# A change to a kernel

A Trainium2 kernel in raw Bass. Each change is traced through the code before it is run; then its result is given, and at the end why.

## The inputs

From the reference program:

~~~python
kernel_name = 'mk_xattn_ffn_d1_seqx_r4_45d182'
~~~

The reference program's inputs, by name, type and shape:

~~~text
x: float32 [32, 128, 256]
ctx_2048: float32 [32, 128, 512]
mask_BxS2_fk1: float32 [32, 128]
L0_xattn_W_src: float32 [512, 512]
L0_xattn_b_src: float32 [512]
L0_xattn_W_tgt: float32 [256, 256]
L0_xattn_b_tgt: float32 [256]
L0_xattn_W_out: float32 [256, 512]
L0_xattn_b_out: float32 [256]
L0_ffn_w1_w: float32 [1024, 256]
L0_ffn_w1_s: float32 [1024]
L0_ffn_w2_w: float32 [1024, 256]
L0_ffn_w2_s: float32 [1024]
L0_ffn_h1_w: float32 [1024, 1024]
L0_ffn_h1_s: float32 [1024]
L0_ffn_h2_w: float32 [1024, 1024]
L0_ffn_h2_s: float32 [1024]
L0_ffn_w3_w: float32 [256, 1024]
L0_ffn_w3_s: float32 [256]
~~~

## The kernel

This version passes the check below. Parts that the changes do not touch are left out, as marked.

~~~python
import numpy as np
import concourse.bass as bass
from concourse import mybir
from contextlib import ExitStack
F32, F32R, I32 = mybir.dt.float32, mybir.dt.float32r, mybir.dt.int32
U16, BF16 = mybir.dt.uint16, mybir.dt.bfloat16
ALU, ACT, AX = mybir.AluOpType, mybir.ActivationFunctionType, mybir.AxisListType
P = 128
B, D, DC, HID = 32, 256, 512, 1024
HEADS, DH = 8, 32
NB = 2
T = NB * P
TILES = B // NB
KD, KC, KH = D // P, DC // P, HID // P
ROWS = P // DH
SCALE = 1.0 / float(np.sqrt(DH))
EPS = 1e-5
CH = 1024
CHUNKS = 2 * KD + 2 * KH + KH * D // CH
EARLY = 2 * KD
WARM = 8
PAD = 8
MASKED = -3.0e38
PER = dict(
# ... lines 25 to 28 left out
    scores_done=1, masked=2, max_ready=2, negmax_ready=2, exp_ready=2, recip=2, probs_ready=2,
    pb_ready=2, p_written=16, p_loaded=64, av_done=2, upd_ready=2,
    o_done=2, x1_ready=2, stats2=4, veps2=2, rstd2=2, xn2_ready=2, x2t_done=2, x2hi_ready=2, x2_ready=2,
    gate_done=4, up_done=4, sil_ready=8, g_ready=8, mid_done=8, gelu_ready=16,
    hi_ready=12, h_ready=12, out_done=2, scaled=1, y_ready=2, stored=16,
)
def program(nc, x, ctxT, mask_row, mask_col, wsT, wvT, wtT, woT, first_rows, second_rows, x_mask_1, w1T, w2T, h1T, h2T,
            w3T, out):
    st = ExitStack()
    with st:
        def sb(name, shape, dt=F32):
            return st.enter_context(nc.sbuf_tensor(name, shape, dt))
        def with_raw(name, k, m):
            at_byte = -(-nc.sbuf_base // 32) * 32
            rounded = sb(name, [P, k, m], F32R)
            return rounded, nc.alloc_sbuf_tensor_at(name + "_raw", [P, k, m], F32, offset=at_byte)
        W1, W1_raw = with_raw("W1", KD, HID)
        W2, W2_raw = with_raw("W2", KD, HID)
# ... lines 47 to 49 left out
        WK, WV = sb("WK", [P, KC, D]), sb("WV", [P, KC, D])
        WQ, WO = sb("WQ", [P, KD, D]), sb("WO", [P, 2 * KD, D])
        NC = 2 * KD + NB + 4 * KH
# ... lines 53 to 62 left out
        look_out = sb("look_out", [P, 2, CH], BF16)
        xt2 = nc.alloc_sbuf_tensor_at("xt2", [P, ROWS, KD, NB, DH], F32, offset=at_byte)
        x2T = nc.alloc_sbuf_tensor_at("x2T", [P, ROWS, KD, NB, DH], F32, offset=at_byte + CH * 2)
        flag = sb("flag", [1, 2], I32)
        x_in, xb, cT = sb("x_in", [P, NB, D]), sb("xb", [P, NB, D]), sb("cT", [P, KC, T])
# ... lines 68 to 74 left out
        vb, v = sb("vb", [P, NB, D]), sb("v", [P, NB, D])
        pr = [sb(f"pr{j}", [P, ROWS, KD, P]) for j in range(NB)]
        mx, nmx, den, rden = (sb(n, [P, NB, HEADS]) for n in ("mx", "nmx", "den", "rden"))
        pb = [sb(f"pb{j}", [P, ROWS, HEADS * DH]) for j in range(NB)]
        upd = sb("upd", [P, NB, KD, P])
        p_dram = [nc.dram_tensor(f"p_dram{j}", (ROWS, P, HEADS * DH), F32, kind="Internal").ap() for j in range(NB)]
        pT = [pr[j][:].rearrange("p r c s -> p (r c s)").rearrange("p (t h b) -> p t h b", t=ROWS, h=HEADS)
              for j in range(NB)]
        x_dram = nc.dram_tensor("x_dram", (ROWS, P, KD * NB * DH), F32, kind="Internal").ap()
        x2_dram = nc.dram_tensor("x2_dram", (ROWS, P, KD * NB * DH), F32, kind="Internal").ap()
        def turned(buf):
            return buf[:].rearrange("p c t -> p (c t)").rearrange("p (a c j i) -> p a c j i", a=ROWS, c=KD, j=NB)
        x1, res, xn2 = sb("x1", [P, NB, D]), sb("res", [P, NB, D]), sb("xn2", [P, NB, D])
        sb("pad", [P, PAD])
        x2h, x2l = sb("x2h", [P, KD, T], F32R), sb("x2l", [P, KD, T], F32R)
        hAh, hAl = sb("hAh", [P, KH, T], F32R), sb("hAl", [P, KH, T], F32R)
        hBh, tile1_home = with_raw("hBh", KH, T)
        hBl = sb("hBl", [P, KH, T], F32R)
        g, sil = sb("g", [P, 2, 2, T]), sb("sil", [P, 4, T])
        y = sb("y", [P, NB, D])
        xt = sb("xt", [P, ROWS, KD, NB, DH])
        cT_1 = tile1_home[:, 0:KC, :]
        x_in_1 = tile1_home[:, KC:KC + NB * D // T, :]
        mrow_1 = tile1_home[:, KC + NB * D // T, :]
        def cT_of(a):
            return cT_1 if isinstance(a, int) and a == 1 else cT[:]
        def x_of(a):
            return x_in_1 if isinstance(a, int) and a == 1 else x_in[:]
        def mrow_of(a):
            return mrow_1 if isinstance(a, int) and a == 1 else mrow
        F = [st.enter_context(nc.psum_tensor(f"F{i}", [P, 2, T], F32)) for i in range(2)]
        G = [st.enter_context(nc.psum_tensor(f"G{i}", [P, 2 * T], F32)) for i in range(2)]
        S = st.enter_context(nc.psum_tensor("S", [P, ROWS, NB, KD, P], F32))
        def s_bank(r):
            return S[:, r].rearrange("p j c s -> p (j c s)")
        def f_bank(i):
            return F[i][:].rearrange("p h t -> p (h t)")
        p_banks = [[s_bank(0), s_bank(1)], [f_bank(0), s_bank(1)]]
        tail_banks = [s_bank(2), s_bank(3)]
        o_banks = [G[0][:], s_bank(0)]
        def xt_bank(a):
            return f_bank(0) if isinstance(a, int) and a == 1 else G[0][:]
        def q_bank(a):
            return s_bank(1) if isinstance(a, int) and a == 1 else G[0][:]
        def k_part(a, c):
            return s_bank(c)[:, 0:T] if isinstance(a, int) and a == 0 else G[1][:, c * T:(c + 1) * T]
        def q_part(a, c):
            return f_bank(1)[:, 0:T] if isinstance(a, int) and a == 0 and c == 1 else q_bank(a)[:, c * T:(c + 1) * T]
        def v_bank(a):
            return f_bank(a) if isinstance(a, int) and a < 2 else G[1][:]
        def gate_banks(q):
            if q % 2:
                return F[0][:], F[1][:]
            return G[0][:].rearrange("p (h t) -> p h t", h=2), G[1][:].rearrange("p (h t) -> p h t", h=2)
        def mid_bank(f, q):
            if q in (6, 10) and isinstance(f, int) and (f == TILES - 1 or f in (0, TILES - 2) and q == 6):
                return G[0][:].rearrange("p (h t) -> p h t", h=2)
            if q == 8 and isinstance(f, int) and f == 0:
                return G[0][:].rearrange("p (h t) -> p h t", h=2)
            return F[q % 2][:]
        def o_bank(a, j):
            if isinstance(a, int) and a == 1:
                return F[0][:, 0, :] if j else G[1][:, 0:D]
            return G[1][:, j * D:(j + 1) * D]
        def sem(name):
            return st.enter_context(nc.semaphore(name))
        x_loaded = sem("x_loaded")
        x_loaded_1 = sem("x_loaded_1")
        ctx_loaded = sem("ctx_loaded")
        ctx_loaded_1 = sem("ctx_loaded_1")
        mrow_loaded = sem("mrow_loaded")
        mcol_loaded = sem("mcol_loaded")
        xn_ready = sem("xn_ready")
        xt_ready = sem("xt_ready")
        x_written = sem("x_written")
        xT_loaded = sem("xT_loaded")
        xt2_ready = sem("xt2_ready")
        x2_written = sem("x2_written")
        x2T_loaded = sem("x2T_loaded")
        mask_bias_ready = sem("mask_bias_ready")
        stats1 = sem("stats1")
        veps1 = sem("veps1")
        rstd1 = sem("rstd1")
        xb_ready = sem("xb_ready")
        res_ready = sem("res_ready")
        xt_done = sem("xt_done")
        k_done = sem("k_done")
        q_done = sem("q_done")
        v_done = sem("v_done")
        xnT_ready = sem("xnT_ready")
        xnO_ready = sem("xnO_ready")
        kT_ready = sem("kT_ready")
        qT_ready = sem("qT_ready")
        vb_ready = sem("vb_ready")
        v_ready = sem("v_ready")
        scores_done = sem("scores_done")
        masked = sem("masked")
        max_ready = sem("max_ready")
        negmax_ready = sem("negmax_ready")
        exp_ready = sem("exp_ready")
        recip = sem("recip")
        probs_ready = sem("probs_ready")
        q_first_done = sem("q_first_done")
        first_masked = sem("first_masked")
        first_max = sem("first_max")
        first_negmax = sem("first_negmax")
        first_exp = sem("first_exp")
        first_recip = sem("first_recip")
        first_probs = sem("first_probs")
        pt_done = sem("pt_done")
        ptA_ready = sem("ptA_ready")
        ptV_ready = sem("ptV_ready")
        pb_ready = sem("pb_ready")
        p_written = [sem(f"p_written{j}") for j in range(NB)]
        p_loaded = [sem(f"p_loaded{j}") for j in range(NB)]
        av_done = sem("av_done")
        upd_ready = sem("upd_ready")
        o_done = sem("o_done")
        x1_ready = sem("x1_ready")
        stats2 = sem("stats2")
        veps2 = sem("veps2")
        rstd2 = sem("rstd2")
        xn2_ready = sem("xn2_ready")
        x2t_done = sem("x2t_done")
        x2hi_ready = sem("x2hi_ready")
        x2_ready = sem("x2_ready")
        gate_done = sem("gate_done")
        up_done = sem("up_done")
        sil_ready = sem("sil_ready")
        g_ready = sem("g_ready")
        mid_done = sem("mid_done")
        gelu_ready = sem("gelu_ready")
        hi_ready = sem("hi_ready")
        h_ready = sem("h_ready")
# ... lines 209 to 231 left out
        def at(name, tile, k):
            value = tile * PER[name] + k
            return max(value, 0) if isinstance(value, int) else value
        big = ((w1T, W1_raw, W1), (w2T, W2_raw, W2), (h1T, H1_raw, H1), (h2T, H2_raw, H2), (w3T, W3_raw, W3))
        chunks = [(src[:, k:k + CH // W.shape[2], :], raw[:, k:k + CH // W.shape[2], :], W[:, k:k + CH // W.shape[2], :])
# ... lines 237 to 240 left out
        def wait_x(engine, a):
            if isinstance(a, int) and a == 1:
                engine.wait_ge(x_loaded_1, 16)
            else:
                engine.wait_ge(x_loaded, 16 if isinstance(a, int) and a == 0 else at("x_loaded", a - 1, 16))
# ... lines 246 to 253 left out
        def wait_mrow(engine, a):
            if isinstance(a, int) and a == 0:
                engine.wait_ge(firsts_loaded, 16)
            elif isinstance(a, int) and a == 1:
                engine.wait_ge(x_loaded_1, 16)
            else:
                engine.wait_ge(mrow_loaded, at("mrow_loaded", a - 2, 16))
        def low_halves(n):
            return chunks[n][1].bitcast(U16).rearrange("p k (m two) -> p (k m) two", two=2)[:, :, 0]
        block = st.enter_context(nc.Block())
        @block.sync
        def _(sp):
            def load_ctx(m):
                sp.wait_ge(v_done, at("v_done", m - 1, 1))
                sp.dma_start(cT[:], ctxT[bass.ds(m, 1)].rearrange("o p n -> (o p) n")).then_inc(ctx_loaded, 16)
            def load_mask_row(m):
                last = 0 if isinstance(m, int) and m == 2 else m - 1
                sp.wait_ge(kT_ready, at("kT_ready", last, 2))
                sp.wait_ge(qT_ready, at("qT_ready", last, 2))
                sp.wait_ge(mask_bias_ready, at("mask_bias_ready", last, 1))
                sp.dma_start(mrow, mask_row[bass.ds(m, 1)].broadcast_to([P, T])).then_inc(mrow_loaded, 16)
            def load_mask_col(m):
                sp.wait_ge(v_ready, at("v_ready", m - 1, 2))
                sp.dma_start(mcol[:], mask_col[bass.ds(m, 1)].rearrange("o p n -> (o p) n")).then_inc(mcol_loaded, 16)
            def load_x(m):
                last = 0 if isinstance(m, int) and m == 2 else m - 1
                sp.wait_ge(xn_ready, at("xn_ready", last, 2))
                sp.wait_ge(xb_ready, at("xb_ready", last, 2))
                sp.dma_start(x_in[:], x[bass.ds(m, 1)].rearrange("o p n -> (o p) n")).then_inc(x_loaded, 16)
            def write_p(a, j):
                sp.wait_ge(pb_ready, at("pb_ready", a - 1, j + 1))
                sp.dma_start(p_dram[j].rearrange("s p n -> p s n"), pb[j][:]).then_inc(p_written[j], 16)
            def read_p(a, j):
                sp.wait_ge(p_written[j], at("p_written", a - 1, 16))
                for s in range(ROWS):
                    sp.dma_start(pr[j][s * DH:(s + 1) * DH].rearrange("p r c s -> p (r c s)").rearrange("p (t n) -> p t n", t=ROWS),
                                 p_dram[j][s].rearrange("(t a) n -> a t n", a=DH)).then_inc(p_loaded[j], 16)
            def turn_x(m):
                sp.wait_ge(xt_ready, at("xt_ready", m - 3, 2))
# ... lines 293 to 298 left out
                for q in range(ROWS):
                    sp.dma_start(xnT[q * DH:(q + 1) * DH].rearrange("p c t -> p (c t)").rearrange("p (a n) -> p a n", a=ROWS),
                                 x_dram[q].rearrange("(a b) n -> b a n", b=DH)).then_inc(xT_loaded, 16)
            def turn_x2(a):
                sp.wait_ge(xt2_ready, at("xt2_ready", a - 1, 2))
# ... lines 304 to 308 left out
                for q in range(ROWS):
                    sp.dma_start(x2T[q * DH:(q + 1) * DH].rearrange("p a c j i -> p a (c j i)"),
                                 x2_dram[q].rearrange("(a b) n -> b a n", b=DH)).then_inc(x2T_loaded, 16)
            def store(f):
                for j in range(NB):
                    sp.wait_ge(y_ready, at("y_ready", f, j + 1))
                    sp.dma_start(out[bass.ds(f * NB + j, 1)].rearrange("o p n -> (o p) n"),
                                 y[:, j, :]).then_inc(stored[j], 16)
# ... lines 317 to 333 left out
            def load_chunks(ns):
                for n in ns:
                    src, raw, _ = chunks[n]
                    sp.dma_start(raw, src).then_inc(chunk_loaded[n], 16)
# ... lines 338 to 390 left out
        def _(pe):
# ... lines 392 to 403 left out
            def project_k_0(ks):
                for k in ks:
                    pe.wait_ge(k_step_loaded[k], 32)
                    for c in range(KD):
                        ins = mm(k_part(0, c), WK[:, k, c * P:(c + 1) * P], cT[:, k, :], start=k == 0, stop=k == KC - 1)
                        if k == KC - 1:
                            ins.then_inc(k_done, 1)
# ... lines 411 to 420 left out
            def project_q(a, cs=range(KD), ks=range(KD)):
# ... lines 422 to 430 left out
                for c in cs:
                    to = q_part(a, c)
                    for k in ks:
                        if by_dma:
                            ins = mm(to.rearrange("p (j a i) -> p j a i", j=NB, a=ROWS), WQ[:, k, c * P:(c + 1) * P],
                                     turned(xnT)[:, :, k].rearrange("p a j i -> p j a i"), start=k == 0, stop=k == KD - 1)
                        else:
                            ins = mm(to, WQ[:, k, c * P:(c + 1) * P], xnT[:, k, :], start=k == 0, stop=k == KD - 1)
                    if c == 0 and isinstance(a, int) and a == 0:
                        ins.then_inc(q_first_done, 1)
                if cs[-1] == KD - 1 and ks[-1] == KD - 1:
                    ins.then_inc(q_done, 1)
            def project_v(a, js=range(NB)):
                pe.wait_ge(wv_loaded, 16)
                wait_ctx(pe, a)
                if isinstance(a, int) and a == 1:
                    pe.wait_ge(qT_ready, at("qT_ready", 0, 2))
                elif not isinstance(a, int) or a > 1:
                    pe.wait_ge(kT_ready, at("kT_ready", a, 2))
                for j in js:
                    for k in range(KC):
                        ins = mm(v_bank(a)[:, j * D:(j + 1) * D], cT_of(a)[:, k, j * P:(j + 1) * P], WV[:, k, :],
                                 start=k == 0, stop=k == KC - 1)
                if js[-1] == NB - 1:
                    ins.then_inc(v_done, 1)
            def scores(a):
# ... lines 457 to 459 left out
                    pe.wait_ge(qT_ready, at("qT_ready", 1, 2))
                for c in range(KD):
                    pe.wait_ge(kT_ready, at("kT_ready", a, c + 1))
                    pe.wait_ge(qT_ready, at("qT_ready", a, c + 1))
                    for j in range(NB):
                        for r in range(ROWS):
                            rows = slice(r * DH, (r + 1) * DH)
                            ins = mm(S[:, r, j, c, :], qT[rows, c, j * P:(j + 1) * P],
                                     kT[rows, c, j * P:(j + 1) * P], start=True, stop=True)
                ins.then_inc(scores_done, 1)
            def transpose_p_0(j, halves):
                for half in halves:
                    if j == 0:
                        pe.wait_ge(probs_ready, at("probs_ready", 0, 1))
                        pe.wait_ge(masked, at("masked", 0, 2))
                    else:
                        pe.wait_ge(v_ready, at("v_ready", 0, 2))
                        pe.wait_ge(ptV_ready, 1)
                        if half == 0:
                            pe.wait_ge(first_probs, 1)
                        else:
                            pe.wait_ge(probs_ready, at("probs_ready", 0, 2))
                    for c in range(KD):
                        for r in (2 * half, 2 * half + 1):
                            ins = nc.tensor.transpose(p_banks[j][c][:, r * P:(r + 1) * P], pr[j][:, r, c, :], ident[:])
                        if half == 1:
                            ins.then_inc(pt_done, 1)
            def attend_0(j):
                pe.wait_ge(v_ready, at("v_ready", 0, 2))
                pe.wait_ge(ptA_ready, j + 1)
                pe.wait_ge(ptV_ready, j + 1)
                for c in range(KD):
                    for r in range(ROWS):
                        h = c * ROWS + r
                        ins = mm(tail_banks[j][r * DH:(r + 1) * DH, c * P:(c + 1) * P], v[:, j, h * DH:(h + 1) * DH],
                                 pr[j][:, r, c, :], start=True, stop=True)
                ins.then_inc(av_done, 1)
            def out_proj_x_0(j):
                pe.wait_ge(xnO_ready, at("xnO_ready", 0, 1))
                pe.wait_ge(wo_loaded, 16)
                if j == 0:
                    pe.wait_ge(qT_ready, at("qT_ready", 0, 2))
                else:
                    pe.wait_ge(ptA_ready, 1)
                for k in range(KD):
                    mm(o_banks[j][:, 0:D], xnO[:, k, j * P:(j + 1) * P], WO[:, k, :], start=k == 0, stop=False)
            def out_proj_u_0(j):
                pe.wait_ge(upd_ready, at("upd_ready", 0, j + 1))
                for k in range(KD):
                    ins = mm(o_banks[j][:, 0:D], upd[:, j, k, :], WO[:, KD + k, :], start=False, stop=k == KD - 1)
                ins.then_inc(o_done, 1)
            def transpose_x2_0(j):
                pe.wait_ge(xn2_ready, at("xn2_ready", 0, j + 1))
                for c in range(KD):
                    ins = nc.tensor.transpose(tail_banks[j][:, c * P:(c + 1) * P], xn2[:, j, c * P:(c + 1) * P], ident[:])
                ins.then_inc(x2t_done, 1)
            def attend(a):
                pe.wait_ge(v_ready, at("v_ready", a, 2))
                if isinstance(a, int) and a in (1, TILES - 1):
                    pe.wait_ge(gelu_ready, at("gelu_ready", a - 1, 6))
                else:
                    pe.wait_ge(qT_ready, at("qT_ready", a + 1, 2))
                for j in range(NB):
                    pe.wait_ge(p_loaded[j], at("p_loaded", a - 1, 64))
                    for c in range(KD):
                        for r in range(ROWS):
                            h = c * ROWS + r
                            to = G[0][r * DH:(r + 1) * DH, (j * KD + c) * P:(j * KD + c + 1) * P]
                            ins = mm(to.rearrange("p (t b) -> p t b", t=ROWS), v[:, j, h * DH:(h + 1) * DH],
                                     pT[j][:, :, r * KD + c, :], start=True, stop=True)
                ins.then_inc(av_done, 2)
            def out_proj(a):
                pe.wait_ge(xnO_ready, at("xnO_ready", a, 1))
                pe.wait_ge(wo_loaded, 16)
                if isinstance(a, int) and a == TILES - 1:
                    pe.wait_ge(g_ready, at("g_ready", a - 1, KH))
                else:
                    pe.wait_ge(vb_ready, at("vb_ready", a + 1, 1))
                for j in range(NB):
                    for k in range(2 * KD):
                        if j == 0 and k == KD:
                            pe.wait_ge(upd_ready, at("upd_ready", a, 2))
                        lhsT = xnO[:, k, j * P:(j + 1) * P] if k < KD else upd[:, j, k - KD, :]
                        ins = mm(G[1][:, j * D:(j + 1) * D], lhsT, WO[:, k, :], start=k == 0, stop=k == 2 * KD - 1)
                ins.then_inc(o_done, 2)
            def out_proj_x(a):
                pe.wait_ge(xnO_ready, at("xnO_ready", a, 1))
                pe.wait_ge(wo_loaded, 16)
                pe.wait_ge(vb_ready, at("vb_ready", a + 1, 1))
                pe.wait_ge(gelu_ready, at("gelu_ready", a - 1, 2))
                for j in range(NB):
                    for k in range(KD):
                        mm(o_bank(a, j), xnO[:, k, j * P:(j + 1) * P], WO[:, k, :], start=k == 0, stop=False)
            def out_proj_u(a):
                pe.wait_ge(upd_ready, at("upd_ready", a, 2))
                for j in range(NB):
                    for k in range(KD):
                        ins = mm(o_bank(a, j), upd[:, j, k, :], WO[:, KD + k, :], start=False, stop=k == KD - 1)
                ins.then_inc(o_done, 2)
            def part_product(bank, W, k, cols, part, first, last, general):
                if general:
                    return mm(bank, W[1][:, k, cols], part[:, k, :].bitcast(F32), start=first, stop=last)
                return mm(bank, W[0][:, k, cols], part[:, k, :], start=first, stop=last)
            def ffn_group(bank, W, cols, hi, lo, general, ready=None):
                kk = W[0].shape[1]
                for k in range(kk):
                    if ready is not None:
                        ready(k)
                    part_product(bank, W, k, cols, hi, k == 0, False, general)
                    ins = part_product(bank, W, k, cols, lo, False, k == kk - 1, general)
                return ins
            def gate_up(f, q, general):
                gate_bank, up_bank = gate_banks(q)
                pe.wait_ge(x2_ready, at("x2_ready", f, 2))
                if q == 1 and isinstance(f, int) and f == 0:
                    pe.wait_ge(xnT_ready, at("xnT_ready", 1, 1))
                elif q == 1:
                    pe.wait_ge(scaled[0], at("scaled", f - 1, 1))
                elif q > 1:
                    pe.wait_ge(sil_ready, at("sil_ready", f, 2 * q - 2))
                for h in range(2):
                    cols = slice((2 * q + h) * P, (2 * q + h + 1) * P)
                    ins = ffn_group(gate_bank[:, h, :], (W1, W1_raw), cols, x2h, x2l, general)
                ins.then_inc(gate_done, 1)
                if q == 0 and isinstance(f, int) and f == 0:
                    pe.wait_ge(kT_ready, at("kT_ready", 1, 2))
                elif q == 1 and isinstance(f, int) and f == 0:
                    pe.wait_ge(vb_ready, at("vb_ready", 1, 1))
                elif q == 1:
                    pe.wait_ge(scaled[1], at("scaled", f - 1, 1))
                elif q > 1:
                    pe.wait_ge(g_ready, at("g_ready", f, 2 * q - 2))
                for h in range(2):
                    cols = slice((2 * q + h) * P, (2 * q + h + 1) * P)
                    ins = ffn_group(up_bank[:, h, :], (W2, W2_raw), cols, x2h, x2l, general)
                ins.then_inc(up_done, 1)
            def middle_bank(f, q):
                if q == 4:
                    pe.wait_ge(sil_ready, at("sil_ready", f, KH))
                elif q == 5:
                    pe.wait_ge(g_ready, at("g_ready", f, KH))
                    if isinstance(f, int) and f == 0:
                        pe.wait_ge(vb_ready, at("vb_ready", 1, 1))
                elif q == 6 and isinstance(f, int) and f == 0:
                    pe.wait_ge(qT_ready, at("qT_ready", 2, 2))
                elif q == 6 and isinstance(f, int) and f >= TILES - 2:
                    pe.wait_ge(sil_ready, at("sil_ready", f, KH - 2))
                elif q == 7 and isinstance(f, int) and (f == 0 or f >= TILES - 2):
                    pe.wait_ge(gelu_ready, at("gelu_ready", f, 4))
                elif q == 8 and isinstance(f, int) and f == 0:
                    pe.wait_ge(upd_ready, at("upd_ready", 1, 2))
                elif q == 8 and isinstance(f, int) and f >= TILES - 2:
                    pe.wait_ge(gelu_ready, at("gelu_ready", f, 2))
                elif q == 10 and isinstance(f, int) and f == 0:
                    pe.wait_ge(gelu_ready, at("gelu_ready", f, 10))
                    pe.wait_ge(x1_ready, at("x1_ready", 1, 2))
                elif q == 10 and isinstance(f, int) and f == TILES - 1:
                    pe.wait_ge(gelu_ready, at("gelu_ready", f, 6))
                else:
                    pe.wait_ge(gelu_ready, at("gelu_ready", f, 2 * (q - 5)))
            def middle_steps(f, q, half, ks, general):
                W, hi, lo = ((H1, H1_raw), hAh, hAl) if q < 8 else ((H2, H2_raw), hBh, hBl)
                m = 2 * (q % 4) + half
                for k in ks:
                    if m == 0 and k % 2 == 0:
                        pe.wait_ge(h_ready, at("h_ready", f, q - 4 + k // 2 + 1))
                    cols = slice(m * P, (m + 1) * P)
                    part_product(mid_bank(f, q)[:, half, :], W, k, cols, hi, k == 0, False, general)
                    ins = part_product(mid_bank(f, q)[:, half, :], W, k, cols, lo, False, k == KH - 1, general)
                if half and ks[-1] == KH - 1:
                    ins.then_inc(mid_done, 1)
            def middle(f, q, half, general):
                if half == 0 and q in (4, 8) and isinstance(f, int) and f == 0:
                    pe.wait_ge(chunk_cast, EARLY + (q // 4) * KH)
                    if q == 8 and general:
                        pe.wait_ge(raw_loaded, 112)
                if half == 0:
                    middle_bank(f, q)
                middle_steps(f, q, half, range(KH), general)
            def middle_three(f, q, general):
                three = (q, q + 1, q + 2)
                for ks in (range(4), (4, 5), (6, 7)):
                    for i in three:
                        if ks[0] == 0:
                            middle_bank(f, i)
                        middle_steps(f, i, 0, ks, general)
                for i in three:
                    middle_steps(f, i, 1, range(KH), general)
            def ffn_out(f, general):
                if isinstance(f, int) and f == 0:
                    pe.wait_ge(chunk_cast, CHUNKS)
                order = ((0, range(6)), (1, range(6)), (0, (6, 7)), (1, (6, 7)))
                if isinstance(f, int) and f == TILES - 1:
                    order = ((0, range(6)), (1, range(4)), (0, (6, 7)), (1, range(4, KH)))
                for j, ks in order:
                    if ks[0] == 0:
                        pe.wait_ge(gelu_ready, at("gelu_ready", f, 14 + 2 * j))
                    for k in ks:
                        if j == 0 and k % 2 == 0:
                            pe.wait_ge(h_ready, at("h_ready", f, 8 + k // 2 + 1))
                        for q, h in enumerate((hAh, hAl)):
                            first, last = k == 0 and q == 0, k == KH - 1 and q == 1
                            lhsT = h[:, k, j * P:(j + 1) * P]
                            if general:
                                ins = mm(F[j][:, 0, :], lhsT.bitcast(F32), W3_raw[:, k, :], start=first, stop=last)
                            else:
                                ins = mm(F[j][:, 0, :], lhsT, W3[:, k, :], start=first, stop=last)
                    if ks[-1] == KH - 1:
                        ins.then_inc(out_done, 1)
            def gates_part(f, a, n, general):
                first = isinstance(f, int) and f == 0
                for q in range(4):
                    gate_up(f, q, general)
                    if first and q == 0:
                        scores(1)
                if n is not None:
                    if first:
                        transposes_x(2)
                    project_k(n, 0)
                    project_k(n, 1)
                    project_q(n)
                    project_v(n)
            def middle_part(f, a, n, general):
                first = isinstance(f, int) and f == 0
                first_scores = isinstance(f, int) and f in (0, TILES - 3)
                ends = isinstance(f, int) and f >= TILES - 2
                for q in range(4, 12):
                    if q == 8 and first:
                        out_proj_x(a)
                    if q == 8 and first_scores:
                        scores(n)
                    if q == 8 and a is not None:
                        attend(a)
                    if q == 8 and n is not None and not first_scores:
                        scores(n)
                    if q == 8 and first:
                        out_proj_u(a)
                    elif q == 8 and a is not None:
                        out_proj(a)
                    if ends and q < 7 or a is None and q in (8, 9, 10):
                        if q % 4 == 0:
                            middle_three(f, q, general)
                    else:
                        for half in range(2):
                            middle(f, q, half, general)
                ffn_out(f, general)
            def first_attention():
                project_v(1, [0])
                transpose_p_0(0, (0, 1))
                out_proj_x_0(0)
                transpose_p_0(1, (0,))
                attend_0(0)
                transpose_p_0(1, (1,))
                out_proj_u_0(0)
                out_proj_x_0(1)
                attend_0(1)
                transposes_x(1)
                out_proj_u_0(1)
                project_v(1, [1])
                transpose_x2_0(0)
                project_q(1, [0], [0])
                transpose_x2_0(1)
                project_q(1, [0], [1])
                project_q(1, [1])
            def tiles(general):
                middle_part(0, 1, 2, general)
                with pe.Fori(1, TILES - 3) as i:
                    gates_part(i, i + 1, i + 2, general)
                    middle_part(i, i + 1, i + 2, general)
                gates_part(TILES - 3, TILES - 2, TILES - 1, general)
                middle_part(TILES - 3, TILES - 2, TILES - 1, general)
                gates_part(TILES - 2, TILES - 1, None, general)
                middle_part(TILES - 2, TILES - 1, None, general)
                gates_part(TILES - 1, None, None, general)
                middle_part(TILES - 1, None, None, general)
            pe.wait_ge(cleared, 1)
            for _ in range(WARM):
                mm(F[0][:, 0, 0:P], upd[:, 0, 0, :], upd[:, 0, 0, :], start=True, stop=True)
            project_k_0((0, 1))
            pe.wait_ge(consts_ready, 4)
            transposes_x(0)
            project_k_0((2, 3))
            project_q(0)
            scores(0)
            project_v(0)
            project_k(1, 0)
            project_k(1, 1)
            first_attention()
            pe.wait_ge(flag_ready, 1)
# ... lines 749 to 765 left out
        def _(act):
            fn = nc.scalar.activation
            def silu(f, q):
                gate_bank, _ = gate_banks(q)
                for p in (2 * q, 2 * q + 1):
# ... lines 771 to 773 left out
                    if isinstance(f, int) and (f or p > 3):
                        act.wait_ge(g_ready, at("g_ready", f, max(p - 3, 0)))
                    fn(sil[:, p % 4, :], gate_bank[:, p % 2, :], ACT.Silu, scale=scols[:, p:p + 1]).then_inc(sil_ready, 1)
            def gelu(f, q):
                act.wait_ge(h_ready, at("h_ready", f, q - 1))
                act.wait_ge(mid_done, at("mid_done", f, q - 3))
                for m in (0, 1):
                    col = KH + 2 * q + m
                    fn(g[:, q % 2, m, :], mid_bank(f, q)[:, m, :], ACT.Gelu,
                       scale=scols[:, col:col + 1]).then_inc(gelu_ready, 1)
            def copy_xnT(a):
                act.wait_ge(xt_done, at("xt_done", a, 1))
                act.wait_ge(q_done, at("q_done", a - 1, 1))
                act.wait_ge(xnO_ready, at("xnO_ready", a - 1, 1))
                fn(xnT[:].rearrange("p c t -> p (c t)"), xt_bank(a), ACT.Copy).then_inc(xnT_ready, 1)
            def keep_xnT(a):
                if isinstance(a, int) and a < 3:
                    act.wait_ge(xnT_ready, at("xnT_ready", a, 1))
                else:
                    act.wait_ge(xT_loaded, at("xT_loaded", a - 3, 64))
                act.wait_ge(o_done, at("o_done", a - 1, 2))
                if isinstance(a, int) and a < 3:
                    fn(xnO[:], xnT[:], ACT.Copy).then_inc(xnO_ready, 1)
                else:
                    for k in range(KD):
                        ins = fn(xnO[:, k, :].rearrange("p (j a i) -> p a j i", j=NB, a=ROWS), turned(xnT)[:, :, k], ACT.Copy)
                    ins.then_inc(xnO_ready, 1)
            def exps(a, j):
                act.wait_ge(negmax_ready, at("negmax_ready", a, j + 1))
                for r in range(ROWS):
                    for c in range(KD):
                        h = r * KD + c
                        ins = fn(pr[j][:, r, c, :], pr[j][:, r, c, :], ACT.Exp, bias=nmx[:, j, h:h + 1],
                                 scale=SCALE, accum_out=den[:, j, h:h + 1])
                ins.then_inc(exp_ready, 1)
            def exps_0(j):
                for r in range(ROWS):
                    if r == 0:
                        act.wait_ge(first_negmax, j + 1)
                    elif r == 2:
                        act.wait_ge(negmax_ready, at("negmax_ready", 0, j + 1))
                    for c in range(KD):
                        h = r * KD + c
                        ins = fn(pr[j][:, r, c, :], pr[j][:, r, c, :], ACT.Exp, bias=nmx[:, j, h:h + 1],
                                 scale=SCALE, accum_out=den[:, j, h:h + 1])
                    if r == 1:
                        ins.then_inc(first_exp, 1)
                ins.then_inc(exp_ready, 1)
            def scale_v(a):
                act.wait_ge(vb_ready, at("vb_ready", a, 1))
                act.wait_ge(mcol_loaded, at("mcol_loaded", a - 1, 16))
                act.wait_ge(av_done, at("av_done", a - 1, 2))
                for j in range(NB):
                    fn(v[:, j, :], vb[:, j, :], ACT.Copy, scale=mcol[:, j:j + 1]).then_inc(v_ready, 1)
            def copy_pT_0(j):
                act.wait_ge(pt_done, 2 * j + 1)
                fn(pr[j][:, :, 0, :], p_banks[j][0].rearrange("p (r t) -> p r t", r=ROWS), ACT.Copy).then_inc(ptA_ready, 1)
            def copy_upd_0(j):
                act.wait_ge(av_done, at("av_done", 0, j + 1))
                fn(upd[:, j].rearrange("p c t -> p (c t)"), tail_banks[j][:, 0:KD * P], ACT.Copy).then_inc(upd_ready, 1)
            def x2_hi_0(j):
                act.wait_ge(x2t_done, at("x2t_done", 0, j + 1))
                fn(x2h[:, :, j * P:(j + 1) * P], tail_banks[j][:, 0:KD * P].rearrange("p (c t) -> p c t", c=KD),
                   ACT.Copy).then_inc(x2hi_ready, 1)
            def copy_upd(a):
                act.wait_ge(av_done, at("av_done", a, 2))
                act.wait_ge(o_done, at("o_done", a - 1, 2))
                fn(upd[:].rearrange("p j c t -> p (j c t)"), G[0][:], ACT.Copy).then_inc(upd_ready, 2)
            def x2_hi(a):
                act.wait_ge(x2T_loaded, at("x2T_loaded", a - 1, 64))
                act.wait_ge(up_done, at("up_done", a - 1, 4))
                for k in range(KD):
                    fn(x2h[:, k, :].rearrange("p (j a i) -> p a j i", j=NB, a=ROWS), x2T[:, :, k], ACT.Copy).then_inc(x2hi_ready, 1)
            def look(ns):
                for n in ns:
                    act.wait_ge(chunk_loaded[n], 16)
                    looked = on_act.index(n)
                    act.wait_ge(act_looked, max(looked - 1, 0))
                    fn(look_out[:, looked % 2, :], low_halves(n), ACT.Copy,
                       accum_out=low_bits[:, n:n + 1]).then_inc(act_looked, 1)
            def tile(f, a, n):
                first = isinstance(f, int) and f == 0
                early = isinstance(f, int) and f == TILES - 2
                for q in range(4):
                    silu(f, q)
                    if first:
                        look((on_act[10:12], on_act[12:13], on_act[13:14], on_act[14:15])[q])
                if first:
                    copy_xnT(2)
                    look(on_act[15:])
                if a is not None:
                    if not early:
                        exps(a, 0)
                    if first:
                        scale_v(1)
                    exps(a, 1)
                for q in range(4, 12):
                    gelu(f, q)
                    if a is not None and q == 7:
                        copy_upd(a)
                        if n is not None:
                            scale_v(n)
                        if isinstance(f, int) and f == TILES - 3:
                            exps(n, 0)
                    if n is not None and q == 8:
                        keep_xnT(n)
                    if a is not None and q == 10:
                        x2_hi(a)
            for k in range(KC):
                act.dma_start(WK[:, k, :], wsT[:, k, :]).then_inc(k_step_loaded[k], 16)
            act.wait_ge(consts_ready, 2)
            fn(act_set[:], neg_half[:, 0:1], ACT.Exp).then_inc(act_set_ready, 1)
            copy_xnT(0)
            keep_xnT(0)
            look(on_act[:3])
            exps_0(0)
            exps_0(1)
            look(on_act[3:4])
            copy_pT_0(0)
            look(on_act[4:5])
            copy_upd_0(0)
            copy_pT_0(1)
            look(on_act[5:6])
            copy_upd_0(1)
            copy_xnT(1)
            look(on_act[6:7])
            keep_xnT(1)
            look(on_act[7:8])
            act.wait_ge(firsts_loaded, 16)
            x2_hi_0(0)
            x2_hi_0(1)
            look(on_act[8:10])
# ... lines 906 to 912 left out
        def _(dve):
            V = nc.vector
            def keep_residual(f):
                dve.wait_ge(x1_ready, at("x1_ready", f, 2))
                dve.wait_ge(y_ready, at("y_ready", f - 1, 2))
                V.tensor_copy(res[:], x1[:]).then_inc(res_ready, 1)
# ... lines 919 to 937 left out
            def mask_bias(a):
                wait_mrow(dve, a)
                V.tensor_scalar(mbias[:], mrow_of(a), 0.0, MASKED, ALU.is_equal, ALU.mult).then_inc(mask_bias_ready, 1)
            def bias_mask_k(a, cs=range(KD)):
                wait_mrow(dve, a)
                dve.wait_ge(scores_done, at("scores_done", a - 1, 1))
                dve.wait_ge(k_done, at("k_done", a, 2))
                for c in cs:
                    V.scalar_tensor_tensor(kT[:, c, :], k_part(a, c), bcols[:, c:c + 1],
                                           mrow_of(a), ALU.add, ALU.mult).then_inc(kT_ready, 1)
# ... lines 948 to 957 left out
            def bias_v(a):
                dve.wait_ge(v_done, at("v_done", a, 1))
                dve.wait_ge(v_ready, at("v_ready", a - 1, 2))
                dve.wait_ge(firsts_loaded, 16)
                V.tensor_tensor(vb[:], v_bank(a).rearrange("p (j n) -> p j n", j=NB),
                                    bv_bc.unsqueeze(1).broadcast_to([P, NB, D]), ALU.add).then_inc(vb_ready, 1)
            def bias_v_0():
                dve.wait_ge(v_done, at("v_done", 0, 1))
                dve.wait_ge(bv_masked, 1)
                dve.wait_ge(vb_ready, at("vb_ready", 0, 1))
                for j in range(NB):
                    V.scalar_tensor_tensor(v[:, j, :], v_bank(0)[:, j * D:(j + 1) * D], mcol_0[:, j:j + 1], vb[:, j, :],
                                           ALU.mult, ALU.add).then_inc(v_ready, 1)
            def mask_scores(a, j):
                dve.wait_ge(scores_done, at("scores_done", a, 1))
                dve.wait_ge(av_done, at("av_done", a - 1, 2))
                dve.wait_ge(mask_bias_ready, at("mask_bias_ready", a, 1))
                bias = mbias[:, j * P:(j + 1) * P].unsqueeze(1).unsqueeze(1).broadcast_to([P, ROWS, KD, P])
                V.tensor_tensor(pr[j][:], S[:, :, j, :, :], bias, ALU.add).then_inc(masked, 1)
            def row_max(a, j):
                dve.wait_ge(masked, at("masked", a, j + 1))
                V.tensor_reduce(mx[:, j, :], pr[j][:].rearrange("p r c s -> p (r c) s"),
                                AX.X, ALU.max).then_inc(max_ready, 1)
                dve.wait_ge(max_ready, at("max_ready", a, j + 1))
                dve.wait_ge(exp_ready, at("exp_ready", a - 1, j + 1))
                V.tensor_scalar_mul(nmx[:, j, :], mx[:, j, :], -SCALE).then_inc(negmax_ready, 1)
            def normalise(a, j):
                dve.wait_ge(exp_ready, at("exp_ready", a, j + 1))
                V.reciprocal(rden[:, j, :], den[:, j, :]).then_inc(recip, 1)
                dve.wait_ge(recip, at("recip", a, j + 1))
                p8 = pr[j][:].rearrange("p r c s -> p (r c) s")
                V.tensor_tensor(p8, p8, rden[:, j, :].unsqueeze(2).broadcast_to([P, HEADS, P]),
                                ALU.mult).then_inc(probs_ready, 1)
# ... lines 991 to 1028 left out
            def copy_pT_0(j):
                dve.wait_ge(pt_done, 2 * j + 2)
                V.tensor_copy(pr[j][:, :, 1, :], p_banks[j][1].rearrange("p (r t) -> p r t", r=ROWS)).then_inc(ptV_ready, 1)
            def turn_blocks(a, j):
                dve.wait_ge(probs_ready, at("probs_ready", a, j + 1))
                dve.wait_ge(p_written[j], at("p_written", a - 1, 0))
                V.transpose(pb[j][:].rearrange("p s (h b) -> p h s b", b=DH),
                            pr[j][:].rearrange("p r c (s b) -> p (r c) s b", b=DH)).then_inc(pb_ready, 1)
            def residual_ln2_stats_0(j):
                dve.wait_ge(o_done, at("o_done", 0, j + 1))
# ... lines 1039 to 1047 left out
            def ln2_apply_0(j):
                dve.wait_ge(rstd2, at("rstd2", 0, j + 1))
                V.tensor_scalar(xn2[:, j, :], x1[:, j, :], mv2[:, j, 0:1], rs2[:, j:j + 1],
                                ALU.subtract, ALU.mult).then_inc(xn2_ready, 1)
            def x2_lo_0(j):
                dve.wait_ge(x2hi_ready, at("x2hi_ready", 0, j + 1))
                part = slice(j * P, (j + 1) * P)
                V.tensor_tensor(x2l[:, :, part], tail_banks[j][:, 0:KD * P].rearrange("p (c t) -> p c t", c=KD),
                                x2h[:, :, part].bitcast(F32), ALU.subtract).then_inc(x2_ready, 1)
# ... lines 1057 to 1082 left out
            def x2_lo(a):
                dve.wait_ge(x2hi_ready, at("x2hi_ready", a, 2))
                dve.wait_ge(up_done, at("up_done", a - 1, 4))
                for k in range(KD):
                    V.tensor_tensor(x2l[:, k, :].rearrange("p (j a i) -> p a j i", j=NB, a=ROWS), x2T[:, :, k],
                                    x2h[:, k, :].rearrange("p (j a i) -> p a j i", j=NB, a=ROWS).bitcast(F32),
                                    ALU.subtract).then_inc(x2_ready, 1)
            def turn_x(a):
                dve.wait_ge(xn_ready, at("xn_ready", a, 2))
                if not isinstance(a, int) or a > 3:
                    dve.wait_ge(x_written, at("x_written", a - 4, 16))
                for j in range(NB):
                    V.transpose(xt[:, :, :, j, :].rearrange("p q c i -> p c q i"),
                                xn[:, j, :].rearrange("p (c q b) -> p c q b", c=KD, q=ROWS)).then_inc(xt_ready, 1)
# ... lines 1097 to 1111 left out
            def split(f, q):
# ... lines 1113 to 1117 left out
                elif q < 8:
                    dve.wait_ge(gelu_ready, at("gelu_ready", f, 2 * (q - 4) + 2))
                    dve.wait_ge(mid_done, at("mid_done", f - 1, 8))
                    if q == 4 and isinstance(f, int) and f == 0:
                        dve.wait_ge(xb_ready, at("xb_ready", 1, 2))
                else:
                    dve.wait_ge(gelu_ready, at("gelu_ready", f, 2 * (q - 4) + 2))
                    dve.wait_ge(mid_done, at("mid_done", f, 4))
                V.tensor_copy(hi[:, pair, :], g[:, q % 2, :, :]).then_inc(hi_ready, 1)
# ... lines 1127 to 1129 left out
            def scale_out(f, j):
                dve.wait_ge(out_done, at("out_done", f, j + 1))
                if j == 0 and isinstance(f, int) and f == 0:
                    dve.wait_ge(seconds_loaded, 16)
                dve.wait_ge(stored[j], at("stored", f - 1, 16))
                V.tensor_tensor(y[:, j, :], F[j][:, 0, :], s3_bc, ALU.mult).then_inc(scaled[j], 1)
            def add_residual(f, j):
                dve.wait_ge(scaled[j], at("scaled", f, 1))
                V.tensor_tensor(y[:, j, :], y[:, j, :], res[:, j, :], ALU.add).then_inc(y_ready, 1)
            def count_low_bits(i, last):
                dve.wait_ge(act_looked, sum(n < last for n in on_act))
                dve.wait_ge(pool_looked, sum(n < last for n in on_pool))
                V.tensor_reduce(low_most[:, i:i + 1], low_bits[:, 0:last], AX.X, ALU.max).then_inc(counted, 1)
            def raise_flag(i):
                dve.wait_ge(low_summed, i + 1)
                V.tensor_scalar(flag[:, i:i + 1], most[:, i:i + 1], 0.0, 1.0, ALU.is_equal, ALU.mult).then_inc(flag_ready, 1)
            def tile(f, a, n, m):
# ... lines 1147 to 1223 left out
                add_residual(f, 1)
            V.memset(upd[:, 0, 0, :], 0.0).then_inc(cleared, 1)
            ln1_stats(0)
            ln1_apply(0)
# ... lines 1228 to 1266 left out
            def inverse_std1(a):
                pool.wait_ge(veps1, at("veps1", a, 1))
                Gp.tensor_tensor(rs1[:], ve1[:], neg_half[:], ALU.pow).then_inc(rstd1, 1)
            def add_bias(a):
                wait_x(pool, a)
                pool.wait_ge(x1_ready, at("x1_ready", a - 1, 2))
                pool.wait_ge(seconds_loaded, 16)
                for j in range(NB):
                    Gp.tensor_tensor(xb[:, j, :], x_of(a)[:, j, :], bo_bc, ALU.add).then_inc(xb_ready, 1)
            def inverse_std2(a):
                pool.wait_ge(veps2, at("veps2", a, 2))
                Gp.tensor_tensor(rs2[:], ve2[:], neg_half[:], ALU.pow).then_inc(rstd2, 2)
            def inverse_std2_0(j):
                pool.wait_ge(veps2, at("veps2", 0, j + 1))
                Gp.tensor_tensor(rs2[:, j:j + 1], ve2[:, j:j + 1], neg_half[:, 0:1], ALU.pow).then_inc(rstd2, 1)
            def sum_low_bits(i):
                pool.wait_ge(counted, i + 1)
                Gp.tensor_reduce(most[:, i:i + 1], low_most[:, i:i + 1], AX.C, ALU.max).then_inc(low_summed, 1)
            def mask_bv():
                pool.wait_ge(firsts_loaded, 16)
                Gp.tensor_scalar(vb[:, 0, :], bv_bc, mcol_0[:, 0:1], None, ALU.mult).then_inc(bv_masked, 1)
                Gp.tensor_scalar(vb[:, 1, :], bv_bc, mcol_0[:, 1:2], None, ALU.mult).then_inc(vb_ready, 1)
            def look(n):
                pool.wait_ge(chunk_loaded[n], 16)
                Gp.tensor_reduce(low_bits[0:1, n:n + 1], low_halves(n), AX.XYZWC, ALU.max).then_inc(pool_looked, 1)
            def cast(n):
                _, raw, W = chunks[n]
                for ns, looked in ((on_act, act_looked), (on_pool, pool_looked)):
                    if n in ns:
                        pool.wait_ge(looked, ns.index(n) + 1)
                Gp.tensor_copy(W, raw).then_inc(chunk_cast, 1)
            def tile(a, n, m):
                inverse_std2(a)
                if n is not None:
                    add_bias(n)
                if m is not None:
                    inverse_std1(m)
# ... lines 1304 to 1350 left out
def kernel(x, ctx_2048, mask_BxS2_fk1, L0_xattn_W_src, L0_xattn_b_src, L0_xattn_W_tgt, L0_xattn_b_tgt,
# ... lines 1352 to 1355 left out
    A = np.asarray
    def by_chunk(w):
        w = A(w).T
        return w.reshape(w.shape[0] // P, P, w.shape[1]).transpose(1, 0, 2)
    def columns(*vs):
        return np.concatenate([A(v).reshape(-1, P).T for v in vs], axis=1)
    def rows(v):
        return np.broadcast_to(A(v).reshape(1, -1), (P, A(v).size))
    Ws, bs = A(L0_xattn_W_src), A(L0_xattn_b_src)
    m = A(mask_BxS2_fk1)
# ... lines 1366 to 1380 left out
    ins = [nc.dram_tensor(n, a.shape, mybir.dt.from_np(a.dtype), kind="ExternalInput").ap() for n, a in arrays.items()]
    out = nc.dram_tensor("out", (B, P, D), F32, kind="ExternalOutput").ap()
    program(nc, *ins, out)
    r = run_bass_kernel_spmd(nc, [arrays], core_ids=[0])
    return r.results[0]["out"]
~~~

## The check

Each version is built for the chip and then run in the instruction-level simulator with its race detector on. The run must end, and the outputs must be finite and agree with the reference within bounds. A version can fail by a data race, a semaphore race, a deadlock, NaN or inf, wrong values, a read of memory that it has not written, or a refusal by the build. The simulator fills memory that was never written with NaN and refuses most reads of bytes that still belong to an earlier tile.

## Change 1, to the kernel above

~~~diff
--- before.py
+++ after.py
@@ -136,6 +136,10 @@
             if isinstance(a, int) and a == 1:
                 return F[0][:, 0, :] if j else G[1][:, 0:D]
             return G[1][:, j * D:(j + 1) * D]
+        def av_bank(a, j):
+            if isinstance(a, int) and a == 1 and j == 1:
+                return f_bank(1)[:, 0:KD * P]
+            return G[0][:, j * KD * P:(j + 1) * KD * P]
         def sem(name):
             return st.enter_context(nc.semaphore(name))
         x_loaded = sem("x_loaded")
@@ -521,13 +525,15 @@
                     pe.wait_ge(qT_ready, at("qT_ready", a + 1, 2))
                 for j in range(NB):
                     pe.wait_ge(p_loaded[j], at("p_loaded", a - 1, 64))
+                    if isinstance(a, int) and a == 1 and j == 1:
+                        pe.wait_ge(gelu_ready, at("gelu_ready", 0, 8))
                     for c in range(KD):
                         for r in range(ROWS):
                             h = c * ROWS + r
-                            to = G[0][r * DH:(r + 1) * DH, (j * KD + c) * P:(j * KD + c + 1) * P]
+                            to = av_bank(a, j)[r * DH:(r + 1) * DH, c * P:(c + 1) * P]
                             ins = mm(to.rearrange("p (t b) -> p t b", t=ROWS), v[:, j, h * DH:(h + 1) * DH],
                                      pT[j][:, :, r * KD + c, :], start=True, stop=True)
-                ins.then_inc(av_done, 2)
+                    ins.then_inc(av_done, 1)
             def out_proj(a):
                 pe.wait_ge(xnO_ready, at("xnO_ready", a, 1))
                 pe.wait_ge(wo_loaded, 16)
@@ -551,8 +557,8 @@
                     for k in range(KD):
                         mm(o_bank(a, j), xnO[:, k, j * P:(j + 1) * P], WO[:, k, :], start=k == 0, stop=False)
             def out_proj_u(a):
-                pe.wait_ge(upd_ready, at("upd_ready", a, 2))
-                for j in range(NB):
+                for j in range(NB):
+                    pe.wait_ge(upd_ready, at("upd_ready", a, j + 1))
                     for k in range(KD):
                         ins = mm(o_bank(a, j), upd[:, j, k, :], WO[:, KD + k, :], start=False, stop=k == KD - 1)
                 ins.then_inc(o_done, 2)
@@ -681,7 +687,7 @@
                     project_v(n)
             def middle_part(f, a, n, general):
                 first = isinstance(f, int) and f == 0
-                first_scores = isinstance(f, int) and f in (0, TILES - 3)
+                first_scores = isinstance(f, int) and f == TILES - 3
                 ends = isinstance(f, int) and f >= TILES - 2
                 for q in range(4, 12):
                     if q == 8 and first:
@@ -836,9 +842,14 @@
                 fn(x2h[:, :, j * P:(j + 1) * P], tail_banks[j][:, 0:KD * P].rearrange("p (c t) -> p c t", c=KD),
                    ACT.Copy).then_inc(x2hi_ready, 1)
             def copy_upd(a):
-                act.wait_ge(av_done, at("av_done", a, 2))
                 act.wait_ge(o_done, at("o_done", a - 1, 2))
-                fn(upd[:].rearrange("p j c t -> p (j c t)"), G[0][:], ACT.Copy).then_inc(upd_ready, 2)
+                if isinstance(a, int) and a == 1:
+                    for j in range(NB):
+                        act.wait_ge(av_done, at("av_done", a, j + 1))
+                        fn(upd[:, j].rearrange("p c t -> p (c t)"), av_bank(a, j), ACT.Copy).then_inc(upd_ready, 1)
+                else:
+                    act.wait_ge(av_done, at("av_done", a, 2))
+                    fn(upd[:].rearrange("p j c t -> p (j c t)"), G[0][:], ACT.Copy).then_inc(upd_ready, 2)
             def x2_hi(a):
                 act.wait_ge(x2T_loaded, at("x2T_loaded", a - 1, 64))
                 act.wait_ge(up_done, at("up_done", a - 1, 4))
~~~

### Trace

1. The hunks in order.
- New `av_bank(a, j)`: PSUM bank F[1], columns 0 to 255, for tile 1 half 1; otherwise G[0], columns j*256 to j*256+255.
- `attend`: an extra wait on `gelu_ready` at 8 for tile 1 half 1, the destination taken from `av_bank`, and `av_done` raised by 1 per j instead of by 2 at the end.
- `out_proj_u`: the wait on `upd_ready` moves into the j loop.
- `first_scores`: true only at f = TILES-3 = 13, so at f = 0 `scores(2)` comes after `attend(1)`.
- `copy_upd`: tile 1 becomes two ScalarE copies with one increment each; the others keep one copy with +2.

2. Addresses. KD*P = 256 and T = 256. The old slice for (j, c) was G[0] columns (2j+c)*128. The new one for j = 0 is c*128 in G[0], and for j = 1, a ≥ 2 it is 256+c*128, the same bytes as before. For a = 1, j = 1 it is F[1] columns c*128. The four r values write partitions 0-31, 32-63, 64-95 and 96-127, so both c together fill the 128 x 256 region. `copy_upd` reads `av_bank(a, j)` whole into `upd[:, j]` flattened as (c t). The old flattening was (j c t), so each value lands where it did. ScalarE may read PSUM, and each output stays inside one bank.

3. Count of `av_done`. `attend_0` gives 1 and 1, total 2. `attend(1)` gives 3 and 4. A middle tile a = 7 goes from 14 to 15 to 16; the last, a = 15, ends at 32. Is any wait met too early by a +1? `copy_upd(1)` waits at(1,1) = 3 and at(1,2) = 4. `scale_v` and `mask_scores` wait at(a - 1, 2) and the other branch of `copy_upd` waits at(a, 2), each a full count. The Trainium skill's TensorE page says MATMULs complete in program order, so 3 means all eight products of j = 0 have landed. All increments come from one in-order engine, so no wait has an ambiguous source.

4. Count of `upd_ready`. Tile 0 leaves 2. The two tile 1 copies give 3 and 4. `out_proj_u(1)` waits 3 before reading `upd[:, 0]` and 4 before `upd[:, 1]`. `middle_bank(0, 8)` waits at(1, 2) = 4. `out_proj_u` runs only at f = 0 with a = 1, so no loop tile uses the halved waits. While TensorE reads `upd[:, 0]`, ScalarE writes `upd[:, 1]`: disjoint bytes.

5. Is F[1] free when half 1 writes it? At f = 0, `mid_bank` gives q = 4 F[0], 5 F[1], 6 G[0], 7 F[1], 8 G[0], 9 F[1], 10 F[0], 11 F[1]. The last user before `attend(1)` is q = 7. Its writes precede on TensorE, and `gelu(0, 7)` reads it, raising `gelu_ready` to 7 and 8. The added wait is `at("gelu_ready", 0, 8)` = 8, so both reads are complete. Earlier users: `v_bank(1)` is F[1], read by `bias_v(1)`, and the q = 5 wait on `vb_ready` covers that. The `up_bank` of odd q is also F[1], and its last consumer is covered by `g_ready` KH at q = 5. The F[1] side closes.

6. Is F[1] overwritten, or its bank touched, before the ScalarE copy ends? After `attend(1)` TensorE runs `scores(2)` in the S banks, `out_proj_u(1)` in G[1] and F[0], then q = 8 in G[0], then q = 9 in F[1]. `middle_bank(0, 9)` itself waits only `gelu_ready` 8, which does not cover the copy. However, both `out_proj_u` at j = 1 and `middle_bank(0, 8)` have already waited for `upd_ready` 4 on this same engine, and that increment is attached to the copy reading F[1]. q = 9 is therefore ordered after it.

7. Bank overlap during the split. ScalarE copies G[0] for j = 0 while TensorE writes F[1] for j = 1: different banks. ScalarE copies F[1] for j = 1 while TensorE may run `scores(2)` in S and the j = 0 part of `out_proj_u` in G[1]. G[0] is next written by q = 8, after `upd_ready` 4. Before j = 0, `attend(1)` still waits `gelu_ready` 6, which frees G[0] from q = 6.

8. Do the open accumulations survive? `out_proj_x(1)` opens groups in G[1] columns 0-255 and F[0] half 0. The Trainium skill's PSUM page says a start clears the written bits of the whole bank over the touched quadrants. Between `out_proj_x` and `out_proj_u`, starts fall only in G[0], F[1] and S. Neither open group loses its bits. The new products in F[1] are single start/stop matmuls, and they do not overlap an open q = 7 group, since that closed at k = 7.

9. Moved `scores(2)`. Its printed waits are `kT_ready` and `qT_ready` of tile 2. The q = 6 bank wait already required `qT_ready(2, 2)`. Lines 457-459 are left out, but `attend(1)` waits `p_loaded` of tile 1, whose data come from masked and normalised scores, so moving later adds safety for S rather than removing it. Could something `attend(1)` needs wait for `scores_done` of tile 2? `mask_scores(2, j)` waits for `av_done` at(1, 2) = 4 as well, so VectorE could never pass it before `attend(1)` completed, in either order. `bias_mask_k(3)` waits `scores_done(2)` but also `k_done(3)`, produced in f = 1.

10. Does the new `gelu_ready` 8 wait close a cycle? `gelu(0, 7)` needs `h_ready` 6 and `mid_done` 4. TensorE issues q = 7 before `attend(1)`, so `mid_done` 4 arrives; q = 7 itself waits `gelu_ready` 4. ScalarE runs gelu 4 to 7 before `copy_upd(1)`, so it is not blocked on `av_done`. `h_ready` 6 needs VectorE's sixth split, which waits `gelu_ready` 4 and `mid_done` of the earlier stage. A cycle would need VectorE's `mask_scores(2)`, or something else that waits for attention of tile 1, ahead of the split for q = 5. The order inside VectorE's `tile` is left out. The old code already held `attend(1)` to `gelu_ready` 6, hence to `h_ready` 5, so only one further split is newly required; no printed line puts a blocker there.

11. ScalarE and out_proj ordering in f = 0: `copy_upd(1)` waits `o_done(0, 2)` = 2, already raised by `out_proj_u_0`. Half 0 is copied at `av_done` 3, half 1 at 4; TensorE needs nothing from ScalarE between these beyond `gelu_ready` 8, which precedes `copy_upd` in ScalarE's order. `scale_v(2)` overwrites `v` only after `av_done` 4, and `mask_scores(2)` overwrites `pr` only after 4, so half 1's operands stay intact.

12. Weighing. Address mapping, counts and bank lifetimes all close. The riskiest new access is the F[1] region of half 1, closed on entry by `gelu_ready` 8 and on exit by `middle_bank(0, 8)` waiting `upd_ready` 4. The residual doubt is the unseen VectorE order around the sixth split. The forecast is that this version passes.

Verdict before the run: it passes the check (chance of passing: 90 in 100).

### Result

The version passed the check.

## Why change 1 passed

A near version failed with a data race:

~~~text
PsumBankConflict: PSUM bank conflict (core 0): Activation READ(G0) and the earlier PE WRITE(G0) both use PSUM bank 2, partitions 0-31, and nothing orders them: the earlier instruction is PE instruction #365 and engine Activation is only synchronized with PE instructions through #360.
Prior Instruction I-858 :  PE Matmult out=[dt.float32@G0_set+384:[[512, 32], [1, 128]]] in=[dt.float32@pr1_set+32:[[1024, 128], [256, 4], [1, 32]], dt.float32@v_set+384:[[512, 128], [1, 32]]] start_tensor_calc=True stop_tensor_calc=True tile_size=(128, 32) tile_position=(0, 0) 
[cut]
~~~

From that version to this one:

~~~diff
--- before.py
+++ after.py
@@ -137,4 +137,8 @@
                 return F[0][:, 0, :] if j else G[1][:, 0:D]
             return G[1][:, j * D:(j + 1) * D]
+        def av_bank(a, j):
+            if isinstance(a, int) and a == 1 and j == 1:
+                return f_bank(1)[:, 0:KD * P]
+            return G[0][:, j * KD * P:(j + 1) * KD * P]
         def sem(name):
             return st.enter_context(nc.semaphore(name))
@@ -522,8 +526,10 @@
                 for j in range(NB):
                     pe.wait_ge(p_loaded[j], at("p_loaded", a - 1, 64))
+                    if isinstance(a, int) and a == 1 and j == 1:
+                        pe.wait_ge(gelu_ready, at("gelu_ready", 0, 8))
                     for c in range(KD):
                         for r in range(ROWS):
                             h = c * ROWS + r
-                            to = G[0][r * DH:(r + 1) * DH, (j * KD + c) * P:(j * KD + c + 1) * P]
+                            to = av_bank(a, j)[r * DH:(r + 1) * DH, c * P:(c + 1) * P]
                             ins = mm(to.rearrange("p (t b) -> p t b", t=ROWS), v[:, j, h * DH:(h + 1) * DH],
                                      pT[j][:, :, r * KD + c, :], start=True, stop=True)
@@ -841,6 +847,5 @@
                     for j in range(NB):
                         act.wait_ge(av_done, at("av_done", a, j + 1))
-                        fn(upd[:, j].rearrange("p c t -> p (c t)"), G[0][:, j * KD * P:(j + 1) * KD * P],
-                           ACT.Copy).then_inc(upd_ready, 1)
+                        fn(upd[:, j].rearrange("p c t -> p (c t)"), av_bank(a, j), ACT.Copy).then_inc(upd_ready, 1)
                 else:
                     act.wait_ge(av_done, at("av_done", a, 2))
~~~

The danger lies in the early copy. `attend` now raises `av_done` after each half, so ScalarE reads half 0 from `G[0]` at `av_done` 3 while TensorE is still writing half 1.

Disjoint columns do not help. The Trainium skill's PSUM page forbids two engines on one bank and quadrant at once, and the checker enforces this per bank and partitions.

The near version kept both halves in `G[0]`. Its message names a PE write at `G0_set+384` from `pr1` and `v_set+384`, which is j = 1, c = 1, r = 0. The Activation read of `G0` is ordered only through PE #360 and the write is #365. The write is the fifth product of half 1, so #360 is the last product of half 0. That makes the read the j = 0 copy, which waits only for the first half.

`return f_bank(1)[:, 0:KD * P]` sends half 1 to another bank. `copy_upd` reads it through the same `av_bank`. The borrowed bank is free because of `pe.wait_ge(gelu_ready, at("gelu_ready", 0, 8))`: `gelu(0, 7)` is its last reader and raises the count to 8. It is reused at q = 9 only after `upd_ready` 4, awaited in `out_proj_u` and in `middle_bank(0, 8)`.

Later tiles keep one bank but copy only after both increments.

The trace in hindsight. The forecast was right. Step 7 decided it, with steps 5 and 6: different banks while the copy and half 1 overlap, and the borrowed bank free on entry and on exit.

Step 10 is false where the sixth split "waits `gelu_ready` 4 and `mid_done` of the earlier stage". For q = 5 the printed wait is `at("mid_done", f - 1, 8)`, the previous tile's count, which is 0 at f = 0. The conclusion stands.

Step 9 set aside the left-out head of `scores`. Step 10 left the VectorE order in `tile` open. The passing run settles that doubt: the extra wait on `gelu_ready` 8 closes no cycle in the simulator. A run on a chip is not run.

To carry over. When a completion signal is split so that a reader starts on the first half, check that the second half's writes go to another PSUM bank or quadrant, not merely other columns, and that the borrowed bank's last reader and next writer are both ordered by waits.
